# A change to a kernel

A Trainium2 kernel in raw Bass. Each change is traced through the code before it is run; then its result is given, and at the end why.

## The inputs

From the reference program:

~~~python
kernel_name = 'mk_conv_preact_d4_conv_nhwc64_99d737'
~~~

The reference program's inputs, by name, type and shape:

~~~text
x: float32 [4, 128, 64, 64]
L0_conv_W_in: float32 [256, 64]
L0_conv_conv_w: float32 [128, 4]
L0_conv_conv_b: float32 [128]
L0_conv_W_x: float32 [36, 128]
L0_conv_W_dt: float32 [128, 4]
L0_conv_b_dt: float32 [128]
L0_conv_A_log: float32 [128, 16]
L0_conv_Dp: float32 [128]
L0_conv_W_out: float32 [64, 128]
L1_conv_W_in: float32 [256, 64]
L1_conv_conv_w: float32 [128, 4]
L1_conv_conv_b: float32 [128]
L1_conv_W_x: float32 [36, 128]
L1_conv_W_dt: float32 [128, 4]
L1_conv_b_dt: float32 [128]
L1_conv_A_log: float32 [128, 16]
L1_conv_Dp: float32 [128]
L1_conv_W_out: float32 [64, 128]
L2_conv_conv_w: float32 [16, 128]
L2_conv_W1: float32 [3456, 3456]
L2_conv_b1: float32 [3456]
L2_conv_W2: float32 [3456, 3328]
L2_conv_b2: float32 [3328]
L2_conv_out_w: float32 [128, 13]
~~~

## The kernel

This version passes the check below. Parts that the changes do not touch are left out, as marked.

~~~python
import concourse.bass as bass
from concourse import mybir
from contextlib import ExitStack
fp32 = mybir.dt.float32
fp32r = mybir.dt.float32r
fp16 = mybir.dt.float16
bf16 = mybir.dt.bfloat16
ALU = mybir.AluOpType
ACT = mybir.ActivationFunctionType
AX = mybir.AxisListType
EXP_LN_TABLES = "natural_log_exp_and_others"
P = 128
B, T, N, F = 4, 128, 64, 64
PIX = N * F
G = F // 2
D = 128
S = 16
R = 4
TAPS = 4
BANK = 512
def wait(eng, sem, value):
    if isinstance(value, int) and value <= 0:
        return
    eng.wait_ge(sem, value)
class Memory:
# ... lines 26 to 32 left out
    def sb(self, name, shape, dt=fp32):
        return self.stack.enter_context(self.nc.sbuf_tensor(f"{self.tag}_{name}", shape, dt))
    def ps(self, name, shape, dt=fp32):
# ... lines 36 to 53 left out
class GroupNorm:
    def __init__(self, nc, sem, tag, X, C, scale_g, bias_g, stats, temps, mean_ps, var_ps, first=0):
        self.nc, self.X, self.C, self.first, self.cols = nc, X, C, first, (B - first) * G
        self.scale_g, self.bias_g = scale_g[:, first * G:B * G], bias_g[:, first * G:B * G]
        self.stats, self.mean_ps, self.var_ps = stats[:, 0:self.cols * 6], mean_ps, var_ps
        self.pair_sum, self.diff, self.square, self.spread, self.dev, self.var, self.root = [
# ... lines 60 to 65 left out
    def vector(self, dve):
        nc, stats, mean_ps = self.nc, self.stats, self.mean_ps
        pair_sum, diff, square, spread = self.pair_sum, self.diff, self.square, self.spread
        dev, var, root = self.dev, self.var, self.root
        Xv = self.X[:, :].rearrange("p (b n f) -> p b n f", b=B, n=N)
        count_half = N
        with dve.Fori(0, G // 4) as g:
            for e in range(4):
                for b in range(self.first, B):
                    nc.vector.bn_stats(out=stats[:, bass.ds(g * 24 + (e + (b - self.first) * G) * 6, 6)],
# ... lines 76 to 82 left out
        st = stats.rearrange("p (g k) -> p g k", k=6)
# ... lines 84 to 93 left out
        step(nc.vector.tensor_scalar(var, self.var_ps[:, 0:self.cols], 1.0 / (P * 2 * N), 1e-5,
# ... lines 95 to 98 left out
        step(nc.vector.tensor_tensor(square, square, var, ALU.mult))
        step(nc.vector.tensor_scalar(square, square, -0.5, 1.5, ALU.mult, ALU.add))
        step(nc.vector.tensor_tensor(self.scale_g, root, square, ALU.mult))
        step(nc.vector.scalar_tensor_tensor(self.bias_g, mean_ps[:, 0:self.cols], -0.5 / P, self.scale_g,
                                            ALU.mult, ALU.mult))
    def tensor_mean(self, pe):
        pe.wait_ge(self.s_chain, 1)
        self.nc.tensor.matmul(self.mean_ps[:, 0:self.cols], self.C["one"][:, :], self.pair_sum,
                              start=True, stop=True).then_inc(self.s_mean, 1)
    def tensor_var(self, pe):
        pe.wait_ge(self.s_chain, 6)
        self.nc.tensor.matmul(self.var_ps[:, 0:self.cols], self.C["one"][:, :], self.spread,
                              start=True, stop=True).then_inc(self.s_var, 1)
    def scalar(self, act):
        act.wait_ge(self.s_chain, 7)
        self.nc.scalar.activation(self.root, self.var, ACT.Sqrt).then_inc(self.s_root, 1)
GN_TEMPS = 7
def group_norm_stats(nc, sem, tag, X, C, scale_g, bias_g):
    with Memory(nc, tag) as m:
        stats = m.sb("stats", [P, B * G * 6])
        temps = [m.sb(f"temp{i}", [P, B * G])[:, :] for i in range(GN_TEMPS)]
        mean_ps = m.ps("mean_ps", [P, BANK])
        var_ps = m.ps("var_ps", [P, BANK])
        gn = GroupNorm(nc, sem, tag, X, C, scale_g, bias_g, stats[:, :], temps, mean_ps, var_ps)
# ... lines 123 to 131 left out
            def _(act):
                gn.scalar(act)
class ImageNorm:
# ... lines 135 to 143 stand in the diff
        self.minus = mem.sb("norm_minus", [P, G])
        self.square = mem.sb("norm_square", [P, G])
        self.dev = self.minus
        self.mean = mem.sb("norm_mean", [P, G])
        self.var = mem.sb("norm_var", [P, G])
        self.root = mem.sb("norm_root", [P, G])
        self.eps = mem.sb("norm_eps", [P, 1])
        self.three_halves = mem.sb("norm_three_halves", [P, 1])
        self.s_const = sem("norm_constants_set")
        self.s_stats = sem("norm_bn_stats_done")
        self.s_join = sem("norm_halves_joined")
# ... lines 155 to 157 left out
        self.s_sum = sem("norm_sum_over_partitions")
        self.s_act = sem("norm_scalar_step")
        self.s_pool = sem("norm_pool_step")
    def groups(self, j):
        return slice(j % B * G, (j % B + 1) * G)
# ... lines 163 to 165 left out
    def vector_stats(self, dve, j):
        nc, mine, m2 = self.nc, self.mine[:, self.groups(j)], self.m2[:, self.groups(j)]
        for g in range(G):
            nc.vector.bn_stats(out=self.stats[:, g * 6:(g + 1) * 6],
                               in_=self.Xv[:, j, :, 2 * g:2 * g + 2]).then_inc(self.s_stats, 1)
        dve.wait_ge(self.s_stats, G * (j + 1))
        st = self.stats.rearrange("p (g k) -> p g k", k=6)
# ... lines 173 to 179 left out
        nc.vector.scalar_tensor_tensor(m2, self.square[:, :], N / 2.0, m2, ALU.mult, ALU.add).then_inc(self.s_join, 1)
    def scalar_stats(self, act, j, k):
# ... lines 182 to 184 left out
        over = self.over.rearrange("p (n e) -> p n e", e=2)
        g = k % G
        if k < G:
# ... lines 188 to 190 left out
            nc.scalar.activation(over, group(g), ACT.Identity, accum_out=self.sums[:, g:g + 1]).then_inc(self.s_first, 1)
            return
        if g == 0:
            act.wait_ge(self.s_first, G * (later + 1))
            nc.scalar.activation(self.mine[:, self.groups(j)], self.sums[:, :], ACT.Identity,
                                 scale=0.5 / N).then_inc(self.s_centre, 1)
            nc.scalar.activation(self.minus[:, :], self.sums[:, :], ACT.Identity, scale=-0.5 / N).then_inc(self.s_centre, 1)
            act.wait_ge(self.s_centre, 2 * (later + 1))
        wait(act, self.s_second, G * later + g)
        at = j % B * G + g
        nc.scalar.activation(over, group(g), ACT.Square, bias=self.minus[:, g:g + 1],
                             accum_out=self.m2[:, at:at + 1]).then_inc(self.s_second, 1)
    def sum(self, pe, ps, j, k):
        nc = self.nc
        if k < 2:
            if k == 1:
                pe.wait_ge(self.s_pool, POOL_STEPS * j + 2)
            elif j < B:
                pe.wait_ge(self.s_join, 3 * j + 3)
            else:
                pe.wait_ge(self.s_centre, 2 * (j - B + 1))
            src = (self.mine, self.m2)[k]
            last = nc.tensor.matmul(ps[:, 0:G], self.C["one"][:, :], src[:, self.groups(j)], start=True, stop=True)
# ... lines 214 to 220 stand in the diff
        square, root, var = self.square[:, :], self.root[:, :], self.var[:, :]
        if i == 0:
            act.wait_ge(self.s_sum, 3 * j + 1)
            op = nc.scalar.activation(self.mean[:, :], ps[:, 0:G], ACT.Identity, scale=1.0 / P)
# ... lines 225 to 227 left out
        if i == 2:
            act.wait_ge(self.s_act, act_done + 2)
            op = nc.scalar.activation(square, square, ACT.Identity, scale=2.0 * N)
        if i == 3:
            act.wait_ge(self.s_sum, 3 * j + 2)
            op = nc.scalar.activation(var, ps[:, 0:G], ACT.Identity, scale=1.0 / (P * 2 * N), bias=self.eps[:, 0:1])
        if i == 4:
            act.wait_ge(self.s_act, act_done + 4)
            op = nc.scalar.activation(root, var, ACT.Ln)
        if i == 5:
            act.wait_ge(self.s_act, act_done + 5)
            op = nc.scalar.activation(root, root, ACT.Exp, scale=-0.5)
        if i == 6:
            act.wait_ge(self.s_pool, pool_done + 4)
# ... lines 242 to 250 stand in the diff
            act.wait_ge(self.s_sum, 3 * j + 3)
            op = nc.scalar.activation(self.norm_c[:, j, :], ps[:, 0:2], ACT.Identity)
        op.then_inc(self.s_act, 1)
    def gpsimd(self, pool, j, i):
        nc, act_done, pool_done = self.nc, ACT_STEPS * j, POOL_STEPS * j
        square, root, m2 = self.square[:, :], self.root[:, :], self.m2[:, self.groups(j)]
        scale, bias = self.scale_g[:, self.groups(j)], self.bias_g[:, self.groups(j)]
        if i == 0:
            pool.wait_ge(self.s_act, act_done + 1)
            op = nc.gpsimd.tensor_tensor(self.dev[:, :], self.mine[:, self.groups(j)], self.mean[:, :], ALU.subtract)
# ... lines 261 to 268 left out
        if i == 3:
            pool.wait_ge(self.s_pool, pool_done + 3)
            op = nc.gpsimd.tensor_tensor(square, square, self.var[:, :], ALU.mult)
# ... lines 272 to 280 left out
def prepare(nc, sem, ins, X, C, Ms, norm, s_x):
    with Memory(nc, "start") as m:
        pick = m.sb("pick", [P, S * P])
        w_in = [m.sb(f"w_in{i}", [P, 2, F]) for i in range(2)]
        cw = [m.sb(f"cw{i}", [P, TAPS]) for i in range(2)]
        wx = [m.sb(f"wx{i}", [R + 2 * S, D]) for i in range(2)]
        wdt = [m.sb(f"wdt{i}", [P, R]) for i in range(2)]
        wout = [m.sb(f"wout{i}", [F, D]) for i in range(2)]
        dp = [m.sb(f"dp{i}", [P, 1]) for i in range(2)]
        taps = [m.sb(f"taps{i}", [P, TAPS + 1, 2, F]) for i in range(2)]
        wdt_t = [m.sb(f"wdt_t{i}", [R, D]) for i in range(2)]
        tap_ps = [m.ps(f"tap_ps{i}", [P, BANK]) for i in range(2)]
        turn_ps = [m.ps(f"turn_ps{i}", [P, BANK]) for i in range(2)]
        f_ps = [m.ps(f"f_ps{i}", [P, BANK]) for i in range(2)]
        sum_ps = [m.ps(f"sum_ps{i}", [P, BANK]) for i in range(2)]
# ... lines 296 to 305 left out
        with nc.Block() as block:
# ... lines 307 to 314 left out
            def _(pool):
                nc.gpsimd.memset(C["ident"][:, :], 0.0).then_inc(s_set, 1)
                nc.gpsimd.memset(pick[:, :], 0.0).then_inc(s_set, 1)
# ... lines 318 to 320 left out
                rows = pick[:, :].rearrange("k (s m) -> k s m", m=P)
                for part in range(2):
                    if part:
                        pool.wait_ge(s_done, part + 1)
                    nc.gpsimd.affine_select(out=rows, in_=rows, compare_op=ALU.not_equal, fill=1.0,
                                            base=-BLOCK * part, pattern=[[-1, S], [0, P]],
# ... lines 327 to 331 left out
            def _(act):
                col = lambda a: a.rearrange("(p o) -> p o", o=1)
                for i in range(2):
                    W = {k: ins[f"L{i}_conv_{k}"] for k in WEIGHTS}
# ... lines 336 to 352 left out
            def _(dve):
                def scale_taps(i):
                    twice = lambda a: a.unsqueeze(1).to_broadcast([P, 2, F])
# ... lines 356 to 365 left out
                def copy_turned(i):
# ... lines 367 to 371 left out
                    for part in range(4):
                        c_from = x_at + R + part // 2 * S
                        nc.vector.tensor_copy(M["w_bc"][:, part * 2 * S:part * 2 * S + S],
                                              turn_ps[i][:, c_from:c_from + S])
                        nc.vector.tensor_copy(M["w_bc"][:, part * 2 * S + S:(part + 1) * 2 * S],
                                              turn_ps[i][:, x_at + R:x_at + R + S])
                    nc.vector.tensor_copy(M["w_out"][:, :], turn_ps[i][:, out_at:out_at + F])
                    dve.wait_ge(s_fused[i], 1)
                    nc.vector.tensor_copy(M["w_dt"][:, :], f_ps[i][:, 0:D])
                nc.vector.memset(C["one"][:, :], 1.0).then_inc(s_one, 1)
                dve.wait_ge(s_done, 1)
                scale_taps(0)
                dve.wait_ge(s_x[0], 16)
                norm.vector_stats(dve, 0)
                copy_turned(0)
# ... lines 387 to 393 stand in the diff
                ident = C["ident"]
                pe.wait_ge(s_done, 1)
                def turn(i):
                    pe.wait_ge(s_load[i], len(WEIGHTS) * 16)
                    pe.wait_ge(s_taps[i], TAPS + 1)
                    for k in range(TAPS):
                        last = nc.tensor.transpose(tap_ps[i][:, k * D:(k + 1) * D],
                                                   taps[i][:, k, :, :].rearrange("p c f -> p (c f)"), ident[:, :])
                    last.then_inc(s_turn[i], 1)
# ... lines 403 to 405 left out
                    nc.tensor.transpose(to[:, x_at:x_at + R + 2 * S], wx[i][:, :],
                                        ident[0:R + 2 * S, 0:R + 2 * S]).then_inc(s_turn[i], 1)
                    nc.tensor.transpose(to[0:R, dt_at:dt_at + D], wdt[i][:, :], ident[:, :]).then_inc(s_turn[i], 1)
                    nc.tensor.transpose(to[:, out_at:out_at + F], wout[i][:, :], ident[0:F, 0:F]).then_inc(s_turn[i], 1)
# ... lines 410 to 415 left out
                norm.sum(pe, sum_ps[0], 0, 0)
                fuse(0)
                norm.sum(pe, sum_ps[1], 0, 1)
                turn(1)
                norm.sum(pe, sum_ps[0], 0, 2)
                fuse(1)
CHUNK_N = 8
PER_IMAGE = N // CHUNK_N
CHUNKS = B * PER_IMAGE
TOTAL = 2 * CHUNKS
LAST = TOTAL - 1
COLS = CHUNK_N * F
HALF = CHUNK_N // 2 * T
TOK = 2 * HALF
BLOCK = 2 * S
LAG = 3
PAIRS, DECAYS, STATES, C_ROWS = 2, 4, 4, 4
# ... lines 433 to 440 stand in the diff
SECOND_STATS = {4: 1, 10: 2, 13: 3}
SUM_AT, SUMS = 14, {0: 0, 1: 1, 3: 2}
ACT_AT = ({}, {1: 0, 6: 1, 7: 2}, {1: 3, 2: 4, 6: 5, 13: 6}, {6: 7, 7: 8}, {1: 9})
POOL_AT = ({}, {3: 0, 10: 1}, {8: 2, 10: 3, 15: 4}, {1: 5}, {})
STAT_UNITS = (2, 6, 7, 10, 13, 14, 15, 16)
def stat_at(c, s):
    if s == 0:
        c, s = c - 1, S
    if s not in STAT_UNITS or c <= PER_IMAGE:
        return None
    j, slot = divmod((c - PER_IMAGE - 1) * len(STAT_UNITS) + STAT_UNITS.index(s), 2 * G)
    return (j + B, slot) if j < B else None
def mamba_layers(nc, sem, tag, X, C, Ms, norm, s_x):
    c_dram = nc.dram_tensor(f"{tag}_c_rows", (2, BLOCK, TOK), fp32, kind="Internal").ap()
    with Memory(nc, tag) as m:
# ... lines 456 to 472 left out
        b_ps = [m.ps(f"b_ps{i}", [P, TOK]) for i in range(PAIRS)]
        y_ps = m.ps("y_ps", [P, TOK])
        prep_ps = m.ps("prep_ps", [P, TOK])
# ... lines 476 to 501 left out
        s_b = sem(f"{tag}_b_row")
        s_decay = sem(f"{tag}_decay_ready")
        s_drive = sem(f"{tag}_drive_ready")
        s_scan = sem(f"{tag}_state_ready")
        s_brow = [sem(f"{tag}_b_row_loaded_{i}") for i in range(B_ROWS)]
        s_start = sem(f"{tag}_start_cleared")
        s_bdrive = sem(f"{tag}_pool_drive_ready")
# ... lines 509 to 515 left out
            return Ms[c // CHUNKS]
        def columns(c):
            c %= CHUNKS
            return slice(c * COLS, (c + 1) * COLS)
# ... lines 520 to 530 stand in the diff
            wait(sp, s_turn, n)
            wait(sp, s_add, n - CHUNKS + 1)
            if n < CHUNKS and n % PER_IMAGE == 0:
                sp.wait_ge(s_x[n // PER_IMAGE], 16)
# ... lines 535 to 538 left out
        def load_c(sp, c, par, s):
            unit = c * S + s
            if s == 0:
                wait(sp, s_cw, 16 * (c + 1))
            wait(sp, s_hc, unit + 1 - C_ROWS)
            sp.dma_start(c_row[:, s % C_ROWS, :], c_dram[par, s].partition_broadcast(P)).then_inc(s_crow[s % C_ROWS], 16)
        def load_b(sp, c, par, s):
            wait(sp, s_cw, 16 * (c + 1))
            wait(sp, s_scan, (c - 1) * S + s + 1)
            sp.dma_start(b_row[:, b_slot(s), :],
                         c_dram[par, S + s].partition_broadcast(P)).then_inc(s_brow[b_slot(s)], 16)
        def pe_prep(pe, n, par, k):
            if k == 0:
# ... lines 552 to 554 left out
                for j in range(CHUNK_N // 2):
                    last = nc.tensor.transpose(prep_ps[:, j * T:(j + 1) * T],
                                               xs[:, 2 * j * F:2 * (j + 1) * F], C["ident"][:, :])
                last.then_inc(s_turn, 1)
            if k in (1, 2):
                if k == 1:
                    wait(pe, s_xt, n + 1)
                for back in (2 * k - 2, 2 * k - 1):
                    for h in range(2):
                        src = xt[rows(h), :].rearrange("p (j t) -> p j t", t=T)
                        dst = prep_ps[:, half(h)].rearrange("p (j t) -> p j t", t=T)
                        last = nc.tensor.matmul(dst[:, :, back:T], weights(n)["w_u"][rows(h), back * D:(back + 1) * D],
                                                src[:, :, 0:T - back], start=(back == 0), stop=(back == TAPS - 1))
                        if back == TAPS - 1:
                            last.then_inc(s_pu, 1)
            if k == 5:
                wait(pe, s_u, n + 1)
                for h in range(2):
                    last = nc.tensor.matmul(prep_ps[:, half(h)], weights(n)["w_bc"][:, :], u[:, half(h)], start=True, stop=True)
                last.then_inc(s_pbc, 1)
            if k == 7:
                wait(pe, s_cc, n + 1)
                wait(pe, s_lo, n + 1)
                for h in range(2):
                    last = nc.tensor.matmul(prep_ps[:, half(h)], weights(n)["w_dt"][:, :], u[:, half(h)], start=True, stop=True)
                last.then_inc(s_pdt, 1)
            if k == 10:
                wait(pe, s_lost, n + 1)
                for h in range(2):
                    nc.tensor.matmul(prep_ps[:, half(h)], weights(n)["w_z"][rows(h), :], xt[rows(h), :],
                                     start=True, stop=True).then_inc(s_pz, 1)
        def pe_rows(pe, c, par, s):
# ... lines 587 to 597 stand in the diff
            unit = c * S + s
            if s == 0:
                wait(pe, s_yz, c)
                for h in range(2):
                    nc.tensor.matmul(y_ps[:, half(h)], weights(c)["diag_Dp"][:, :], u[:, half(h)], start=True, stop=False)
            wait(pe, s_hc, unit + 1)
            for h in range(2):
                last = nc.tensor.matmul(y_ps[:, half(h)], C["ident"][:, :], state[:, s % STATES, half(h)], start=False,
                                        stop=(s == S - 1))
            last.then_inc(s_y, 1)
        def pe_out(pe, c, prep):
# ... lines 609 to 613 left out
            for n in range(CHUNK_N):
                at = 2 * (n % (CHUNK_N // 2)) + n // (CHUNK_N // 2)
                last = nc.tensor.matmul(prep_ps[:, at * F:(at + 1) * F], yz[:, n * T:(n + 1) * T],
                                        weights(c)["w_out"][:, :], start=True, stop=True)
            last.then_inc(s_out, 1)
        def act_prep(act, n, par, k):
# ... lines 620 to 631 left out
                wait(act, s_gu, 3 * n + 1)
                nc.scalar.activation(gu[:, :], gu[:, :], ACT.Ln, bias=1.0).then_inc(s_gu, 1)
            if k == 4:
                wait(act, s_gu, 3 * n + 2)
# ... lines 636 to 642 stand in the diff
                                     ACT.Copy).then_inc(s_cc, 1)
            if k == 8:
                wait(act, s_pdt, n + 1)
                wait(act, s_dtu, n - 1)
                wait(act, s_decay, S * (n - 1))
# ... lines 648 to 666 left out
        def act_unit(act, c, par, s):
            unit = c * S + s
            if s == 0:
                wait(act, s_dt, c + 1)
                if is_first(c):
                    wait(act, s_edge, 1)
# ... lines 673 to 679 stand in the diff
            else:
                wait(act, s_scan, unit + 1 - DECAYS)
                to = decay[:, s % DECAYS, :]
            nc.scalar.activation(seq(to), seq(dt[:, par, :]), ACT.Exp,
                                 scale=weights(c)["A"][:, s:s + 1]).then_inc(s_decay, 1)
        def dve_prep(dve, n, par, k):
            if k == 4:
                wait(dve, s_gu, 3 * n + 3)
                wait(dve, s_y, S * (n - 1) + 1)
# ... lines 689 to 698 left out
                nc.vector.scalar_tensor_tensor(gu[:, :], gu[:, :], -1.0, prep_ps[:, :],
                                               ALU.add, ALU.subtract).then_inc(s_lost, 1)
            if k == 13:
# ... lines 702 to 708 stand in the diff
            wait(dve, s_b, by_dve(c, s))
            nc.vector.tensor_tensor(b_ps[s % PAIRS][:, :], dtu[:, par, :], b_ps[s % PAIRS][:, :],
                                    ALU.mult).then_inc(s_drive, 1)
        def dve_scan(dve, c, par, s):
# ... lines 713 to 719 stand in the diff
            else:
                wait(dve, s_drive, by_dve(c, s))
                by, add = decay[:, s % DECAYS, :], b_ps[s % PAIRS][:, :]
            nc.vector.tensor_tensor_scan(state[:, s % STATES, :], by, add, 0.0, ALU.mult, ALU.add).then_inc(s_scan, 1)
        def dve_gate(dve, c, par):
            wait(dve, s_y, S * (c + 1))
# ... lines 726 to 731 left out
        def pool_prep(pool, n, par, k):
# ... lines 733 to 737 left out
                wait(pool, s_log1p, n + 1)
                wait(pool, s_pos, n + 1)
                nc.gpsimd.tensor_tensor(dt[:, par, :], ln_e[:, :], dt[:, par, :], ALU.add).then_inc(s_dt, 1)
# ... lines 741 to 753 stand in the diff
            unit = c * S + s
            wait(pool, s_scan, unit + 1)
            wait(pool, s_crow[s % C_ROWS], 16 * (c * S // C_ROWS + s // C_ROWS + 1))
# ... lines 757 to 760 left out
        def pe_norm(pe, c):
            j, phase = NORM_JOB.get(c, (None, None))
            if phase in SUMS:
                wait(pe, s_sz, c + 2)
                norm.sum(pe, spare_ps, j, SUMS[phase])
# ... lines 766 to 777 left out
                norm.gpsimd(pool, j, POOL_AT[phase][s])
        def behind(c, par, s, lag):
            if s >= lag:
                return c, par, s - lag
# ... lines 782 to 788 stand in the diff
            if s == LOAD_AT and prep and c + 2 < TOTAL:
                load_xs(sp, c + 2)
        def pe_unit(pe, c, par, s, prep):
            pe_rows(pe, c, par, s)
# ... lines 793 to 814 left out
            dve_scan(dve, c, par, s)
        def pool_unit(pool, c, par, s, prep):
            late = behind(c, par, s, 1)
            if late:
# ... lines 819 to 825 stand in the diff
            for c in range(TOTAL):
                for s in range(S):
                    unit_step(eng, c, c % 2, s, c < LAST)
        with nc.Block() as block:
            @block.sync
            def _(sp):
# ... lines 832 to 834 left out
                for c in range(TOTAL):
                    for k in range(S):
                        sp_unit(sp, c, c % 2, k, c < LAST)
                sp.wait_ge(s_xs, 16 * TOTAL)
                sp.wait_ge(s_cw, 16 * TOTAL)
# ... lines 840 to 846 stand in the diff
                    pe_prep(pe, 0, 0, k)
                run(pe, pe_unit)
                for s in range(S - LAG, S):
                    pe_sum(pe, LAST, LAST % 2, s)
                pe_out(pe, LAST, False)
            @block.scalar
            def _(act):
                for k in range(S):
# ... lines 855 to 857 left out
            def _(dve):
                for k in range(S):
# ... lines 860 to 864 left out
                dve_gate(dve, LAST, LAST % 2)
                dve_add(dve, LAST)
            @block.gpsimd
            def _(pool):
# ... lines 869 to 872 left out
                for k in range(S):
                    pool_prep(pool, 0, 0, k)
                run(pool, pool_unit)
                pool_product(pool, LAST, LAST % 2, S - 1)
GRID = 4
SIDE = N // GRID
L = SIDE * SIDE
ROWS = GRID * GRID * B
TOP = L // 10
OC = P // 10 + 1
HID = TOP * P + L
KT = HID // P
# ... lines 885 to 887 left out
ROWS_PER_BANK = 16
# ... lines 889 to 892 left out
def top_blocks(nc, sem, tag, X, C, W, scale_g, bias_g):
    rec_dram = nc.dram_tensor(f"{tag}_rec", (3, 2, ROWS, WCOLS), bf16, kind="Internal").ap()
    with Memory(nc, tag) as m:
# ... lines 896 to 904 left out
        tiles = [(w, k, c) for w in ("W1", "W2") for k in range(KT) for c in range(2)]
# ... lines 906 to 912 left out
        with Memory(nc, tag + "a") as a:
            xt = a.sb("xt", [P, ROWS, 2, P])
            shared = a.sb("shared", [P, HID])
# ... lines 916 to 933 left out
            shift = shared[:, 0:16 * (2 * ROWS - 1)].rearrange("p (g k) -> p g k", g=16)
            picker = shared[:, 0:2 * ROWS * TOP].rearrange("p (a r k) -> p a r k", a=2, r=ROWS)
# ... lines 936 to 962 left out
            gn = GroupNorm(nc, sem, tag + "g", X, C, scale_g, bias_g,
# ... lines 964 to 971 left out
            with nc.Block() as block:
# ... lines 973 to 995 left out
                def _(act):
# ... lines 997 to 999 left out
                    def copy(i):
# ... lines 1001 to 1012 left out
                def _(dve):
# ... lines 1014 to 1062 left out
                    src = prob[:, :]
                    for k in range(4):
                        step(nc.vector.max(best[:, k, :], src))
                        if k < 3:
                            step(nc.vector.match_replace(out=left[:, k % 2, :], in_to_replace=best[:, k, :],
                                                         in_values=src, imm_value=-1.0))
                            src = left[:, k % 2, :]
# ... lines 1070 to 1107 left out
                    for q in range(4):
                        rows = slice(q * ROWS_PER_BANK, (q + 1) * ROWS_PER_BANK)
# ... lines 1110 to 1115 left out
                def _(pe):
                    ident = C["ident"]
                    def turn(i):
                        wait(pe, s_flat, i + 1)
                        wait(pe, s_xtc, i - 1)
                        for part in range(4):
                            last = nc.tensor.transpose(xt_ps[i % 2][:, part * P:(part + 1) * P],
                                                       flat[:, i % FLAT, part * P:(part + 1) * P], ident[:, :])
                        last.then_inc(s_xt, 1)
# ... lines 1125 to 1129 left out
                    for r in range(ROWS):
                        g = r // B
                        last = nc.tensor.matmul(score_ps[0:ROWS, 0:L], shift[:, g, ROWS - 1 - r:2 * ROWS - 1 - r],
                                                pixels(r, slice(0, SIDE)), start=(r == 0), stop=(r == ROWS - 1))
                    last.then_inc(s_score, 1)
# ... lines 1135 to 1141 left out
                    for k, src in enumerate((place, ex, mask, keep)):
                        for h in range(2):
                            last = nc.tensor.transpose(turn_ps[:, (2 * k + h) * ROWS:(2 * k + h + 1) * ROWS],
                                                       src[:, h * P:(h + 1) * P], ident[0:ROWS, 0:ROWS])
                    last.then_inc(s_turn, 1)
# ... lines 1147 to 1153 left out
                            nc.tensor.matmul(pick_ps[q][:, 0:ROWS_PER_BANK * TOP], C["one"][:, :],
                                             offset[:, h, mine, :].rearrange("p r k -> p (r k)"),
                                             start=(h == 0), stop=False)
                    pe.wait_ge(s_pick, 6)
                    pe.wait_ge(s_xtc, ROWS // 2)
                    for r in range(ROWS):
                        q, at = divmod(r, ROWS_PER_BANK)
                        for h in range(2):
                            last = nc.tensor.matmul(pick_ps[q][:, at * TOP:(at + 1) * TOP],
                                                    xt[:, r, h, :], picker[:, h, r, :],
                                                    start=False, stop=(h == 1 and at == ROWS_PER_BANK - 1))
                        if at == ROWS_PER_BANK - 1:
                            last.then_inc(s_feat, 1)
        with Memory(nc, tag + "b") as b_:
# ... lines 1168 to 1195 left out
            with nc.Block() as block:
# ... lines 1197 to 1209 left out
                def _(pe):
                    def product(first, lhs, bias, width):
                        one = C["one"][0:1, 0:ROWS]
# ... lines 1213 to 1218 left out
                        for k in range(KT):
# ... lines 1220 to 1222 left out
                            for i, c, at, n in spans:
                                last = nc.tensor.matmul(acc[i][lanes[c], 0:n], lhs(k),
                                                        slot(first + 2 * k + c)[:, i * BANK:i * BANK + n],
                                                        start=False, stop=(k == KT - 1))
                            last.then_inc(s_used, 2)
# ... lines 1228 to 1231 left out
                    for j in range(16):
                        pe.wait_ge(s_relu, ready[j])
                        rows = P if 16 + j < KT else ROWS
                        last = nc.tensor.transpose(
                            turn_ps[j // 4][:, j % 4, :, :].rearrange("p c r -> p (c r)")[:, 0:rows],
                            hidden[0:rows, j * P:(j + 1) * P], C["ident"][0:rows, 0:rows])
                        if j % 4 == 3:
                            last.then_inc(s_ht, 1)
# ... lines 1240 to 1242 left out
                def _(act):
# ... lines 1244 to 1251 left out
                    for x, (i, lo, hi, n) in enumerate(pieces(OUT)):
                        act.wait_ge(s_left, x + 1)
                        at = slice(i * BANK + lo, i * BANK + hi)
                        nc.scalar.activation(rec[1][0:n, at], rec_left[0:n, at], ACT.Copy).then_inc(s_mid, 1)
                @block.vector
                def _(dve):
# ... lines 1258 to 1265 left out
                    for x, (i, lo, hi, n) in enumerate(pieces(OUT)):
                        dve.wait_ge(s_high, max(y for y, piece in enumerate(pieces(OUT)) if piece[0] == i) + 1)
                        at = slice(i * BANK + lo, i * BANK + hi)
                        nc.vector.tensor_tensor(rec_left[0:n, at], acc[i][0:n, lo:hi], rec[0][0:n, at],
                                                ALU.subtract).then_inc(s_left, 1)
                    for x, (i, lo, hi, n) in enumerate(pieces(OUT)):
                        dve.wait_ge(s_left, x + 1)
                        dve.wait_ge(s_mid, x + 1)
                        at = slice(i * BANK + lo, i * BANK + hi)
                        nc.vector.tensor_tensor(rec[2][0:n, at], rec_left[0:n, at], rec[1][0:n, at],
                                                ALU.subtract).then_inc(s_low, 1)
        with Memory(nc, tag + "c") as c_:
# ... lines 1278 to 1282 left out
            with nc.Block() as block:
                @block.sync
                def _(sp):
                    for term, (copy, _) in enumerate(PAIRS_OF_PARTS):
                        for c, n in ((0, WCOLS // L), (1, OC - WCOLS // L)):
                            first = term * OC + c * (WCOLS // L)
                            sp.dma_start(grid[first:first + n, :].rearrange("o (r l) -> o r l", l=L),
                                         rec_dram[copy, c, :, 0:n * L].rearrange("r (o l) -> o r l", l=L)).then_inc(s_grid, 16)
# ... lines 1291 to 1298 left out
                def _(dve):
                    Xv = X[:, :].rearrange("p (n h w) -> p n h w", n=B, h=N)
                    for i in range(ROWS // 2):
# ... lines 1302 to 1304 left out
                        at = Xv[:, n:n + 2, gi * SIDE:(gi + 1) * SIDE, gj * SIDE:(gj + 1) * SIDE]
                        nc.vector.tensor_tensor(
                            at, at, acc[i % 8][:, :].rearrange("p (n h w) -> p n h w", n=2, h=SIDE), ALU.add).then_inc(s_add, 1)
SHIFT_UP = 10.0
def attend(nc, sem, tag, X, C, scale_g, bias_g):
    n2, n4 = PIX // 4, PIX // 16
    size = {k: (N // k + 2) ** 2 for k in (2, 4)}
    kept = {k: nc.dram_tensor(f"{tag}_kept{k}", (P, B, size[k]), fp32, kind="Internal").ap() for k in (2, 4)}
    with Memory(nc, tag + "p") as pm:
        pooled = {2: pm.sb("pool2", [P, B, n2]), 4: pm.sb("pool4", [P, B, n4])}
        result = {k: pm.sb(f"out{k}", [P, B, size[k]]) for k in (2, 4)}
        average(nc, sem, tag, X, pooled, scale_g, bias_g)
# ... lines 1317 to 1319 left out
    attention(nc, sem, f"{tag}s1", C, PIX, None, (X, scale_g, bias_g, kept), None)
def keep(nc, sem, tag, kept, result):
# ... lines 1322 to 1324 left out
    with nc.Block() as block:
        @block.vector
        def _(dve):
            views = []
            for k in (4, 2):
# ... lines 1330 to 1332 left out
                for to, at in ((0, 1), (w + 1, w)):
                    nc.vector.tensor_copy(view[:, :, 1:w + 1, to], view[:, :, 1:w + 1, at]).then_inc(s_side, 1)
            for n, (w, view) in enumerate(views):
                dve.wait_ge(s_side, 2 * n + 2)
                for to, at in ((0, 1), (w + 1, w)):
                    nc.vector.tensor_copy(view[:, :, to, :], view[:, :, at, :]).then_inc(s_edge, 1)
# ... lines 1339 to 1344 left out
def average(nc, sem, tag, X, pooled, scale_g, bias_g):
    with Memory(nc, tag + "v") as m:
# ... lines 1347 to 1350 left out
        with nc.Block() as block:
            @block.vector
            def _(dve):
# ... lines 1354 to 1358 left out
                for b in range(B):
                    xv = X[:, b * PIX:(b + 1) * PIX].rearrange("p (q e) -> p q e", e=2)
                    rows = pair[:, :].rearrange("p (y e g) -> p y e g", e=2, g=G)
# ... lines 1362 to 1375 left out
def attention(nc, sem, tag, C, n, small, full, small_out):
    W = min(BANK, n)
# ... lines 1378 to 1383 left out
    EXPW = min(2 * BANK, KEYS)
# ... lines 1385 to 1389 left out
    with Memory(nc, tag) as m:
        if full:
            X, scale_g, bias_g, kept = full
# ... lines 1393 to 1446 left out
        def stage(dve, b, blk):
# ... lines 1448 to 1453 left out
            if full:
                rows = W // F
                src = X[:, b * PIX + blk * W:b * PIX + (blk + 1) * W].rearrange("p (h g e) -> p h g e", h=rows, e=2)
                x = xn[:, :]
                dst = x.rearrange("p (h g e) -> p h g e", h=rows, e=2)
                per = lambda t: t[:, b * G:(b + 1) * G].unsqueeze(1).unsqueeze(3).to_broadcast([P, rows, G, 2])
                wait(dve, s_xl, count)
                nc.vector.tensor_tensor(dst, src, per(scale_g), ALU.mult).then_inc(s_mul, 1)
                dve.wait_ge(s_mul, count + 1)
                nc.vector.tensor_tensor(dst, dst, per(bias_g), ALU.add).then_inc(s_xn, 1)
# ... lines 1464 to 1485 left out
        def pe_values(pe, b, i, par, kb):
            r = b * QT + i
            for mt in range(kb * G4, (kb + 1) * G4):
# ... lines 1489 to 1500 left out
                if mt == MT - 1:
                    lows()
                    last = high(True)
                else:
                    high(False)
                    last = lows()
                if j == PMT - 1:
                    last.then_inc(s_pv, 1)
# ... lines 1509 to 1513 left out
        def act_exp(act, b, i, par, j):
# ... lines 1515 to 1520 left out
            src = s_sb[:, par, j * EXPW:(j + 1) * EXPW]
            nc.scalar.activation(eh[:, part, off:off + EXPW], src, ACT.Exp, bias=shift[:, par:par + 1]).then_inc(s_eh, 1)
            nc.scalar.activation(src, src, ACT.Exp, bias=shift[:, par:par + 1]).then_inc(s_e, 1)
# ... lines 1524 to 1564 left out
        def dve_update(dve, b, i, par):
            r = b * QT + i
            wait(dve, s_ot, r + 1)
            if full:
                at = X[:, bass.ds(i * P + b * PIX, P)]
                nc.vector.tensor_tensor(at, at, t_ps[:, 0:P], ALU.add).then_inc(s_x, 1)
            else:
                w = {PIX // 4: N // 2, PIX // 16: N // 4}[n]
                rows = P // w
# ... lines 1574 to 1576 left out
        def dve_band(dve, b, k, piece):
            g = b * (QT // 4) + k
            rows = X[:, bass.ds(k * 4 * P + b * PIX, 4 * P)]
# ... lines 1580 to 1590 left out
            if piece == 1:
                wait(dve, s_band, 4 * g)
                for s, share in enumerate((0.375, 0.125, 0.125, 0.375)):
                    at = s // 2 * 2
# ... lines 1595 to 1622 left out
            if piece == 7:
                wait(dve, s_mid4, 4 * g + 4)
                for s, share in enumerate((0.375, 0.125, 0.125, 0.375)):
                    at = s // 2 * 2
# ... lines 1627 to 1699 left out
        with nc.Block() as block_:
            @block_.sync
            def _(sp):
                def load_small(g):
# ... lines 1704 to 1706 left out
                    for tile, scale, rows in ((small2, 2, 4), (small4, 4, 2)):
                        w = N // scale + 2
                        sp.dma_start(tile[:, :, :], kept[scale][:, b, k * rows * w:(k + 1) * rows * w + 2 * w].rearrange(
# ... lines 1710 to 1756 left out
def program(nc, ins, out):
    stack = ExitStack()
    with stack:
        def sem(name):
            return stack.enter_context(nc.semaphore(name))
        def sb(name, shape, dt=fp32):
            return stack.enter_context(nc.sbuf_tensor(name, shape, dt))
        X = sb("X", [P, B * PIX])
        C = {"ident": sb("ident", [P, P]), "one": sb("one", [P, P])}
# ... lines 1766 to 1772 stand in the diff
                   "conv_b": m.sb(f"conv_b{i}", [P, 1]), "neg_conv_b": m.sb(f"neg_conv_b{i}", [P, 1]),
                   "b_dt": m.sb(f"b_dt{i}", [P, 1])} for i in range(2)]
            norm_c = m.sb("norm_c", [P, 2 * B, 2])
            with Semaphores(nc) as sem_m:
                s_x = [sem_m(f"x_loaded_{b}") for b in range(B)]
                norm = ImageNorm(nc, sem_m, m, X, C, scale_g, bias_g, norm_c)
                prepare(nc, sem_m, ins, X, C, Ms, norm, s_x)
                mamba_layers(nc, sem_m, "mamba", X, C, Ms, norm, s_x)
        top_blocks(nc, sem, "l2", X, C, {k: ins[f"L2_conv_{k}"] for k in
                   ("conv_w", "W1", "b1", "W2", "b2", "out_w")}, scale_g, bias_g)
        group_norm_stats(nc, sem, "l3g", X, C, scale_g, bias_g)
        attend(nc, sem, "l3", X, C, scale_g, bias_g)
        store_x(nc, sem, X, out)
def kernel(**inputs):
# ... lines 1787 to 1795 left out
    out = nc.dram_tensor("out", (B, T, N, F), fp32, kind="ExternalOutput").ap()
    program(nc, ins, out)
    return run_bass_kernel_spmd(nc, [arrays], core_ids=[0]).results[0]["out"]
~~~

## The check

Each version is built for the chip and then run in the instruction-level simulator with its race detector on. The run must end, and the outputs must be finite and agree with the reference within bounds. A version can fail by a data race, a semaphore race, a deadlock, NaN or inf, wrong values, a read of memory that it has not written, or a refusal by the build. The simulator fills memory that was never written with NaN and refuses most reads of bytes that still belong to an earlier tile. The race detector takes semaphore waits and drains, with what follows from them, as order. Queue order serves between TensorE's matmuls and transposes, except in the row-tile case below; on another engine it does not order a compute instruction's write after an earlier compute instruction's read, whatever the distance. It also counts as data races, when nothing orders them, two engines on one PSUM bank and 32-partition quadrant, reads included; two matmuls from different row tiles of one tiling mode into one bank and quadrant; and two Pool instructions in which different Q7 cores both read or both write the same 16 partitions, the cores being counted from each operand's start partition. A wait on an engine's compute instruction covers its earlier compute instructions. Most reads of SBUF or PSUM bytes last written under another tensor's name are refused, padding included.

## Change 1, to the kernel above

~~~diff
--- before.py
+++ after.py
@@ -135,9 +135,9 @@
     def __init__(self, nc, sem, mem, X, C, scale_g, bias_g, norm_c):
         self.nc, self.C, self.scale_g, self.bias_g, self.norm_c = nc, C, scale_g, bias_g, norm_c
         self.Xv = X[:, :].rearrange("p (b n f) -> p b n f", b=B, n=N)
-        shared = mem.sb("norm_shared", [P, 2 * N + 4 * F])
+        shared = mem.sb("norm_shared", [P, 2 * N + 2 * F])
         self.stats, self.over = shared[:, 0:G * 6], shared[:, 0:2 * N]
-        self.rows = shared[0:1, 2 * N:2 * N + 4 * F].rearrange("p (k f) -> p k f", k=2)
+        self.rows = [shared[k:k + 1, 2 * N:2 * N + 2 * F] for k in (0, P // 2)]
         self.mine = mem.sb("norm_mine", [P, B * G])
         self.m2 = mem.sb("norm_m2", [P, B * G])
         self.sums = mem.sb("norm_sums", [P, G])
@@ -214,7 +214,7 @@
         if k == 2:
             pe.wait_ge(self.s_act, ACT_STEPS * j + 9)
             for i in range(2):
-                last = nc.tensor.matmul(ps[:, i:i + 1], self.rows[0:1, i, :], self.C["one"][0:1, 0:1], start=True, stop=True)
+                last = nc.tensor.matmul(ps[:, i:i + 1], self.rows[i], self.C["one"][i * P // 2:i * P // 2 + 1, 0:1], start=True, stop=True)
         last.then_inc(self.s_sum, 1)
     def scalar(self, act, ps, j, i):
         nc, act_done, pool_done = self.nc, ACT_STEPS * j, POOL_STEPS * j
@@ -242,9 +242,10 @@
             op = nc.scalar.activation(square, square, ACT.Identity, scale=-0.5, bias=self.three_halves[:, 0:1])
         if i in (7, 8):
             act.wait_ge(self.s_pool, pool_done + 6)
-            src = (self.scale_g, self.bias_g)[i - 7][0:1, self.groups(j)]
+            at = (i - 7) * P // 2
+            src = (self.scale_g, self.bias_g)[i - 7][at:at + 1, self.groups(j)]
             for copy in range(2):
-                dst = self.rows[0:1, i - 7, copy * F:(copy + 1) * F].rearrange("p (g e) -> p g e", e=2)
+                dst = self.rows[i - 7][:, copy * F:(copy + 1) * F].rearrange("p (g e) -> p g e", e=2)
                 op = nc.scalar.activation(dst, src.unsqueeze(2).to_broadcast([1, G, 2]), ACT.Identity,
                                           scale=(1.0, -1.0)[i - 7])
         if i == 9:
@@ -387,7 +388,7 @@
                 scale_taps(1)
                 copy_turned(1)
                 dve.wait_ge(s_done, 3)
-                for i, unit in enumerate(DVE_UNITS):
+                for i, unit in enumerate(SPREAD):
                     nc.vector.tensor_copy(C["pick"][:, i * P:(i + 1) * P], pick[:, unit * P:(unit + 1) * P])
             @block.tensor
             def _(pe):
@@ -433,8 +434,11 @@
 C_AT = 2 * BLOCK
 GATE_AT, OUT_AT, ADD_AT = 2, 14, 15
 LOAD_AT, C_WRITE_AT = 8, 8
-POOL_UNITS = (2, 4, 6, 8, 10)
-DVE_UNITS = tuple(s for s in range(S) if s not in POOL_UNITS)
+POOL_UNITS = ((2, 4, 6, 8, 10), (2, 4, 6, 8))
+DVE_UNITS = tuple(tuple(s for s in range(S) if s not in units) for units in POOL_UNITS)
+SPREAD = tuple(s for s in range(S) if any(s in units for units in DVE_UNITS))
+def drives(units, c):
+    return (c + 1) // 2 * len(units[0]) + c // 2 * len(units[1])
 B_ROWS, DRIVE_AHEAD, B_LOAD_AHEAD = 5, 2, 2
 NORM_AT = [None] + [5 * (j - 1) for j in range(1, B)] + [PER_IMAGE * (j - B + 2) + 1 for j in range(B, 2 * B)]
 NORM_JOB = {first + phase: (j, phase) for j, first in enumerate(NORM_AT) if first is not None for phase in range(5)}
@@ -520,11 +524,13 @@
         def half(h):
             return slice(h * HALF, (h + 1) * HALF)
         def by_dve(c, s):
-            return c * len(DVE_UNITS) + sum(1 for k in DVE_UNITS if k <= s)
+            return drives(DVE_UNITS, c) + sum(1 for k in DVE_UNITS[c % 2] if k <= s)
         def by_pool(c, s):
-            return c * len(POOL_UNITS) + sum(1 for k in POOL_UNITS if k <= s)
+            return drives(POOL_UNITS, c) + sum(1 for k in POOL_UNITS[c % 2] if k <= s)
         def b_slot(s):
-            return POOL_UNITS.index(s)
+            return POOL_UNITS[0].index(s)
+        def b_loads(c, s):
+            return c + 1 if s in POOL_UNITS[1] else c // 2 + 1
         def rows(h):
             return slice(h * F, (h + 1) * F)
         def load_xs(sp, n):
@@ -587,11 +593,11 @@
             unit = c * S + s
             if s == 0:
                 wait(pe, s_lo, c + 1)
-            if s in POOL_UNITS:
+            if s in POOL_UNITS[c % 2]:
                 return
             wait(pe, s_scan, unit + 1 - PAIRS)
             for h in range(2):
-                last = nc.tensor.matmul(b_ps[s % PAIRS][:, half(h)], C["pick"][:, DVE_UNITS.index(s) * P:(DVE_UNITS.index(s) + 1) * P],
+                last = nc.tensor.matmul(b_ps[s % PAIRS][:, half(h)], C["pick"][:, SPREAD.index(s) * P:(SPREAD.index(s) + 1) * P],
                                         bc[:, par, half(h)], start=True, stop=True)
             last.then_inc(s_b, 1)
         def pe_sum(pe, c, par, s):
@@ -636,7 +642,7 @@
                 nc.scalar.activation(gu[:, :], gu[:, :], ACT.Exp, scale=-1.0).then_inc(s_gu, 1)
             if k == 5:
                 wait(act, s_pbc, n + 1)
-                wait(act, s_b, len(DVE_UNITS) * (n - 1))
+                wait(act, s_b, drives(DVE_UNITS, n - 1))
                 nc.scalar.activation(bc[:, par, :], prep_ps[:, :], ACT.Copy).then_inc(s_hi, 1)
                 wait(act, s_u, n + 1)
                 nc.scalar.activation(c_out[C_AT:C_AT + BLOCK, :], prep_ps[C_AT:C_AT + BLOCK, :],
@@ -673,7 +679,7 @@
                     wait(act, s_zero, DECAYS)
             by_t = lambda a: a.rearrange("p (q t) -> p q t", t=T)
             seq = lambda a: by_t(a)[:, :, 1:T]
-            if s in POOL_UNITS:
+            if s in POOL_UNITS[c % 2]:
                 wait(act, s_scan, unit + 1 - PAIRS)
                 to = b_ps[s % PAIRS][:, :]
                 nc.scalar.activation(by_t(to)[:, :, 0], zero[:, :], ACT.Copy).then_inc(s_start, 1)
@@ -702,7 +708,7 @@
                 wait(dve, s_gz, 3 * n + 3)
                 nc.vector.tensor_tensor(sz[:, par, :], prep_ps[:, :], gz[:, :], ALU.mult).then_inc(s_sz, 1)
         def dve_drive(dve, c, par, s):
-            if s in POOL_UNITS:
+            if s in POOL_UNITS[c % 2]:
                 return
             if s == 0:
                 wait(dve, s_dtu, c + 1)
@@ -713,7 +719,7 @@
             unit = c * S + s
             wait(dve, s_decay, unit + 1)
             wait(dve, s_y, unit + 1 - STATES)
-            if s in POOL_UNITS:
+            if s in POOL_UNITS[c % 2]:
                 wait(dve, s_start, by_pool(c, s))
                 wait(dve, s_bdrive, by_pool(c, s))
                 by, add = b_ps[s % PAIRS][:, :], b_row[:, b_slot(s), :]
@@ -741,13 +747,13 @@
             if k == 13:
                 wait(pool, s_dt, n + 1)
                 wait(pool, s_u, n + 1)
-                wait(pool, s_drive, len(DVE_UNITS) * (n - 1))
-                wait(pool, s_bdrive, len(POOL_UNITS) * (n - 1))
+                wait(pool, s_drive, drives(DVE_UNITS, n - 1))
+                wait(pool, s_bdrive, drives(POOL_UNITS, n - 1))
                 nc.gpsimd.tensor_tensor(dtu[:, par, :], dt[:, par, :], u[:, :], ALU.mult).then_inc(s_dtu, 1)
         def pool_drive(pool, c, par, s):
-            if s == POOL_UNITS[0]:
+            if s == POOL_UNITS[0][0]:
                 wait(pool, s_dtu, c + 1)
-            wait(pool, s_brow[b_slot(s)], 16 * (c + 1))
+            wait(pool, s_brow[b_slot(s)], 16 * b_loads(c, s))
             row = b_row[:, b_slot(s), :]
             nc.gpsimd.tensor_tensor(row, row, dtu[:, par, :], ALU.mult).then_inc(s_bdrive, 1)
         def pool_product(pool, c, par, s):
@@ -782,7 +788,7 @@
             return None if is_first(c) else (c - 1, 1 - par, S + s - lag)
         def sp_unit(sp, c, par, s, prep):
             load_c(sp, c, par, s)
-            if s + B_LOAD_AHEAD in POOL_UNITS:
+            if s + B_LOAD_AHEAD in POOL_UNITS[c % 2]:
                 load_b(sp, c, par, s + B_LOAD_AHEAD)
             if s == C_WRITE_AT and prep:
                 write_c(sp, c + 1, 1 - par)
@@ -819,7 +825,7 @@
                 pool_product(pool, *late)
             if prep:
                 pool_prep(pool, c + 1, 1 - par, s)
-            if s + DRIVE_AHEAD in POOL_UNITS:
+            if s + DRIVE_AHEAD in POOL_UNITS[c % 2]:
                 pool_drive(pool, c, par, s + DRIVE_AHEAD)
             pool_norm(pool, c, s)
         def run(eng, unit_step):
@@ -840,7 +846,7 @@
                 for i in range(C_ROWS):
                     sp.wait_ge(s_crow[i], 16 * TOTAL * S // C_ROWS)
                 for i in range(B_ROWS):
-                    sp.wait_ge(s_brow[i], 16 * TOTAL)
+                    sp.wait_ge(s_brow[i], 16 * b_loads(LAST, POOL_UNITS[0][i]))
             @block.tensor
             def _(pe):
                 for k in range(S):
@@ -1766,7 +1772,7 @@
         scale_g = sb("scale_g", [P, B * G])
         bias_g = sb("bias_g", [P, B * G])
         with Memory(nc, "mamba") as m:
-            C["pick"] = m.sb("pick", [P, len(DVE_UNITS) * P], fp32r)
+            C["pick"] = m.sb("pick", [P, len(SPREAD) * P], fp32r)
             Ms = [{"w_u": m.sb(f"w_u{i}", [P, TAPS * D]), "w_z": m.sb(f"w_z{i}", [P, D]), "w_dt": m.sb(f"w_dt{i}", [P, D]),
                    "w_bc": m.sb(f"w_bc{i}", [P, 4 * BLOCK]), "w_out": m.sb(f"w_out{i}", [P, F]),
                    "diag_Dp": m.sb(f"diag_Dp{i}", [P, D]), "A": m.sb(f"A{i}", [P, S]),
~~~

### Trace

1. Hunks in order.
- `ImageNorm.__init__`: `shared` shrinks from 2N+4F = 384 to 2N+2F = 256 columns; `rows` becomes two [1,128] views, partitions 0 and 64, columns 128..255.
- `sum`, k == 2: matmul i takes `rows[i]` and `one` from partition i·64, writes `ps[:, i:i+1]`, `s_sum`.
- `scalar`, i = 7, 8: source and destination move to partition 0 or 64.
- `prepare`: `C["pick"]` copies run over `SPREAD`.
- Constants: `POOL_UNITS`, `DVE_UNITS` per chunk parity; `SPREAD`, `drives`.
- `by_dve`, `by_pool`, `b_slot`, new `b_loads`.
- `pe_rows`: parity test, `pick` index, `b_ps`.
- `act_prep` k = 5: wait on `s_b`.
- `act_unit`, `dve_drive`, `dve_scan`: parity tests.
- `pool_prep`, `pool_drive`: waits on `s_drive`, `s_bdrive`, `s_dtu`, `s_brow`.
- `sp_unit`, `pool_unit`: parity tests; final `s_brow` waits.
- `program`: `pick` sized by `SPREAD`.

2. Constants. Even chunks: Pool has 2,4,6,8,10 (5 units), DVE 11. Odd chunks: Pool has 2,4,6,8 (4), DVE 12, unit 10 included. `SPREAD` = (0,1,3,5,7,9,10,11,12,13,14,15), 12 units. `pick` grows by 128 × 4 = 512 bytes per partition; `shared` loses 128 × 4 = 512 bytes. SBUF use is unchanged.

3. Layout of `shared`. `stats` is `shared[:, 0:G * 6]`, columns 0..191, which overlaps `rows` at 128..191. The old `rows` began at column 128 as well, on partition 0; the new one adds partition 64. Does a `bn_stats` write on partition 64 escape ordering? `stats` is written on all 128 partitions by one instruction per group, and `rows[1]` is written at ACT step 8 and read by the k == 2 matmul, the same steps as before. Whatever semaphore chain ordered the partition-0 accesses of those instructions orders the partition-64 accesses, since the instructions and waits are the same. `over` ends at column 127 and does not touch `rows`.

4. ACT steps 7 and 8. Step 7: `at` = 0·128//2 = 0, source `scale_g[0:1]`, destination `rows[0]`. Step 8: `at` = 64, source `bias_g[64:65]`, destination `rows[1]`, copies at columns 128..191 and 192..255. Is `bias_g` on partition 64 written and equal to partition 0? `gpsimd` uses `bias = self.bias_g[:, self.groups(j)]`, all partitions, and `mean` and `var` come from a matmul with the all-ones `C["one"][:, :]`, so every partition holds the same value. `act.wait_ge(self.s_pool, pool_done + 6)` precedes the read. Source and destination both start at 64, the start of a quadrant. Values are as before.

5. Legality of the k == 2 matmuls. i = 0: `lhsT` = `rows[0]`, [1,128] at partition 0; `rhs` = `one[0:1, 0:1]`. i = 1: `i * P // 2` = 64, `lhsT` [1,128] at partition 64, `rhs` = `one[64:65, 0:1]`. The Trainium skill, "TensorE: Matmul & The Clock Gate", states that the row tile position follows the partition where both operands start in SBUF, at 0, 32, 64 or 96. Both operands start at 64, so the instruction is legal, and `one` is set on all partitions by `nc.vector.memset(C["one"][:, :], 1.0)`.

6. The same two matmuls as PSUM writers. Matmul 0 has K = 1 at row position 0; matmul 1 has K = 1 at row position 64. Same shapes, hence the same tiling mode, different row tiles. Outputs are `ps[:, 0:1]` and `ps[:, 1:2]`, 128 partitions each. First call: `norm.sum(pe, sum_ps[0], 0, 2)` in `prepare`; `sum_ps[0]` is [128, 512] fp32, 2 KiB per partition, and columns 0 and 1 are bytes 0..7, one bank, all four quadrants. Does anything order them? The loop is

`for i in range(2): last = nc.tensor.matmul(...)` followed by `last.then_inc(self.s_sum, 1)`.

The only wait, `pe.wait_ge(self.s_act, ACT_STEPS * j + 9)`, stands before the loop; the first matmul increments nothing, and no wait or drain lies between them. The Trainium skill, "PSUM — Partial Sum Buffer", states that different row tiles cannot use one bank at once, that software has to synchronise them, and that such a pair raises a collision or gives silently wrong sums at 1-2 columns. The check names this pair as a data race and excludes row tiles from queue order.

7. Do the printed `rows(h)` matmuls contradict step 6? They use partitions 0..63 and 64..127, but write `prep_ps[:, half(h)]` with HALF = 4·128 = 512 fp32, one bank per row tile. They avoid exactly this conflict. Before the change both k == 2 matmuls sat at row 0. The race of step 6 stands, in `prepare`, for j = 0.

8. Counters. `drives(DVE_UNITS, c)`: c = 0 → 0, c = 1 → 11, c = 2 → 23, c = 3 → 34. `drives(POOL_UNITS, c)`: 0, 5, 9, 14. These are the units of all earlier chunks. For n − 1 = −1: 0·11 + (−1)·12 = −12, skipped by `wait`; n − 1 = 0 gives 0, skipped too. `by_dve(1, 10)` = 11 + |{0,1,3,5,7,9,10}| = 18, and `s_b` reaches 18 with that unit's matmuls. `by_pool(1, 8)` = 5 + 4 = 9. At LAST = 63: `by_dve(63, 15)` = 32·11 + 31·12 + 12 = 736 = 32·23. Counts agree.

9. `s_brow`. Slots 0..3 load every chunk, `b_loads` = c + 1. Slot 4 (unit 10) loads on even chunks: c = 0 → 1, c = 2 → 2, c = 62 → 32. Final waits: 16·64 for slots 0..3, `b_loads(63, 10)` = 32, so 512 for slot 4. Reuse of slot 4 at c = 2: `wait(sp, s_scan, (c - 1) * S + s + 1)` = 27, beyond chunk 0's scan of unit 10 (count 11); scan 27 does not depend on this load, so no cycle forms.

10. `b_ps[0]` at unit 10 of odd chunks. TensorE now writes it after `wait(pe, s_scan, unit + 1 - PAIRS)`, which covers the scan of unit 8, the last reader. ACT's writes for unit 8 are covered because that scan waits on `s_decay` and `s_start`. Unit 12 waits on the scan of unit 10. The decay goes to `decay[:, 2, :]` after `wait(act, s_scan, unit + 1 - DECAYS)`. `C["pick"]` slot `SPREAD.index(10)` = 6 is filled in `prepare` from `pick[:, 1280:1408]`. `s_dtu` is awaited at unit 2, present in both parities. Part of the unit order (lines 793 to 814) is left out. The printed waits close these accesses.

11. Weighing. Space is unchanged and the new operands are legal, so the build should accept the kernel. The parity counters are consistent, and the riskiest new access there, TensorE's write of `b_ps[0]` at unit 10, is closed by its `s_scan` wait. The fault is the pair of matmuls from row tiles 0 and 64 into one bank of `sum_ps[0]` with nothing between them, present on every schedule and met in `prepare`, before any chunk runs. The run is expected to stop there with a data race.

Verdict before the run: it fails with a data race (chance of passing: 5 in 100).

### Result

The version failed with a data race.

~~~text
PsumBankConflict: PSUM bank conflict (core 0): PE WRITE(start_sum_ps0) and the earlier PE WRITE(start_sum_ps0) both use PSUM bank 6, partitions 0-31, and nothing orders them: the earlier instruction is PE instruction #20 and engine PE is only synchronized with PE instructions through #11. PSUM collision: two Tensor Engine matmuls from different row tiles (stationary operands at SBUF partitions 0 and 64, tiling mode 32x128) write the same PSUM bank quadrant (partitions 0-127 and 0-127) without ordering. The PE array runs different row tiles of one tiling mode concurrently; on trn2 this is NRT error 1004 (PSUM_COLLISION) at 4 or more fp32 columns per matmul and silently wrong sums at 1-2 columns.
Prior Instruction I-275 :  PE Matmult wait:S[norm_scalar_step]>=9 out=[dt.float32@start_sum_ps0_set:[[512, 128], [1, 1]]] in=[dt.float32@one_set:[[128, 1], [1, 1]], dt.float32@mamba_norm_shared_set+128:[[256, 1], [1, 128]]] start_tensor_calc=True stop_tensor_calc=True tile_size=(32, 128) tile_position=(0, 0) 
Current Instruction I-276 :  PE Matmult out=[dt.float32@start_sum_ps0_set+1:[[512, 128], [1, 1]]] in=[dt.float32@one_set+8192:[[128, 1], [1, 1]], dt.float32@mamba_norm_shared_set+16512:[[256, 1], [1, 128]]] start_tensor_calc=True stop_tensor_calc=True tile_size=(32, 128) tile_position=(64, 0)  update:S[norm_sum_over_partitions]++1
~~~

## Trying a fix

Step 6 of the trace found this fault. PE instructions I-275 and I-276 are its matmuls 0 and 1, with tile_position (0, 0) and (64, 0), both writing PSUM bank 6. A repair must make matmul 1 wait for matmul 0's completion.

~~~diff
--- before.py
+++ after.py
@@ -157,4 +157,5 @@
         self.s_second = sem("norm_second_pass")
         self.s_sum = sem("norm_sum_over_partitions")
+        self.s_row = sem("norm_first_row_turned")
         self.s_act = sem("norm_scalar_step")
         self.s_pool = sem("norm_pool_step")
@@ -216,4 +217,7 @@
             for i in range(2):
                 last = nc.tensor.matmul(ps[:, i:i + 1], self.rows[i], self.C["one"][i * P // 2:i * P // 2 + 1, 0:1], start=True, stop=True)
+                if i == 0:
+                    last.then_inc(self.s_row, 1)
+                    pe.wait_ge(self.s_row, j + 1)
         last.then_inc(self.s_sum, 1)
     def scalar(self, act, ps, j, i):
~~~

Matmul 0 raises `s_row` on completion, and the wait for j + 1 holds matmul 1 until then. Jobs 0 to 7 each pass once in order, so the count fits, and `s_sum` keeps three increments per job. One more semaphore is needed. The parity schedule has not yet run; a left-out line that still counts units the old way is the main remaining risk. Chance of passing: 86 in 100.

The patched version passed the check.

The pass confirms the cause and, in the simulator, the parity schedule and the bias row on partition 64; the patched version was not run on a chip. The patch cures the fault: matmul 1 starts only after matmul 0 has completed. It keeps the whole change and costs one semaphore and one wait per job. The sentence before the run that a repair must make matmul 1 wait is too strict: writing the two outputs to different banks, or keeping both rows in one row tile, would also remove the conflict. The forecast's risk of a left-out line counting the old way did not come true.

## Why change 1 failed

The Trainium skill, "PSUM — Partial Sum Buffer", gives the deciding rule: different row tiles may not use one bank at the same time, and software must synchronise them. Before the change both matmuls read partition 0, so they shared one row tile and TensorE queue order served. A chip would be exposed as well: that page reports silently wrong sums at 1-2 fp32 columns, and each matmul here writes one (not run on a chip).

The trace in hindsight. Step 6 decided it, and the run bore it out. Step 3's reason is false in part: before the change ACT step 8 wrote columns 256..383, clear of `stats` (columns 0..191), so the overlap of the bias row with `stats` at columns 128..191 is new and is not one that the old kernel already had to order. Its conclusion, that this overlap is ordered, rested on a semaphore chain that is not all printed; the patched version keeps the overlap and passed, which clears it in the simulator. Step 5's legality claim holds, since the build accepted the second matmul at row position 64. Step 4 rested in part on the left-out write of `bias_g`, and step 10 in part on the left-out unit order; the patched version keeps both the partition-64 source and the parity schedule of steps 8 to 10, and its pass clears them in the simulator. The trace named no second fault, and none showed.

To carry over. When a change moves a matmul's operands to another start partition, its row tile can change: check whether a neighbouring matmul from another row tile of the same tiling mode writes the same PSUM bank and quadrant, since queue order does not separate them and a wait or an explicit drain, a different bank or quadrant, or one common row tile is needed.
